# Rescheduling of the final residual add on the Vector engine in the `finish` phase

A Trainium2 kernel in raw Bass, reviewed for correctness before it was run.

## The reference

~~~python
import numpy as np
import jax
import jax.numpy as jnp
def _softmax(x, axis=-1):
    return jax.nn.softmax(x, axis=axis)
def _gelu(x):
    return jax.nn.gelu(x, approximate=True)
def _silu(x):
    return jax.nn.silu(x)
def _sigmoid(x):
    return jax.nn.sigmoid(x)
def _layernorm(x, axis=-1, eps=1e-05):
    m = jnp.mean(x, axis=axis, keepdims=True)
    v = jnp.var(x, axis=axis, keepdims=True)
    return (x - m) / jnp.sqrt(v + eps)
def _scatter_add(tgt, idx, src, axis=0):
    return tgt.at[idx].add(src)
def _segment_sum(src, seg, n):
    return jax.ops.segment_sum(src, seg, n)
kernel_name = 'mk_adaln_d1_jaxref_r4_faec64'
def setup_inputs(seed: int=0):
    np.random.seed(seed)
    _w = jnp.asarray
    def _L0_attn_setup():
        import jax, jax.numpy as jnp
        import numpy as np
        Q_H, KV_H, DIM = (32, 8, 1024)
        HEAD_DIM = DIM // Q_H
        FACTOR = Q_H // KV_H
        BS, SL = (2, 512)
        key = jax.random.key(seed)
        ks = jax.random.split(key, 9)
        s_in = 1.0 / np.sqrt(DIM)
        x = jax.random.normal(ks[0], (BS, SL, DIM), dtype=jnp.float32)
        wq_w = jax.random.uniform(ks[1], (DIM, Q_H * HEAD_DIM), jnp.float32, -s_in, s_in)
        wq_b = jax.random.uniform(ks[2], (Q_H * HEAD_DIM,), jnp.float32, -s_in, s_in)
        wk_w = jax.random.uniform(ks[3], (DIM, KV_H * HEAD_DIM), jnp.float32, -s_in, s_in)
        wk_b = jax.random.uniform(ks[4], (KV_H * HEAD_DIM,), jnp.float32, -s_in, s_in)
        wv_w = jax.random.uniform(ks[5], (DIM, KV_H * HEAD_DIM), jnp.float32, -s_in, s_in)
        wv_b = jax.random.uniform(ks[6], (KV_H * HEAD_DIM,), jnp.float32, -s_in, s_in)
        wo_w = jax.random.uniform(ks[7], (DIM, DIM), jnp.float32, -s_in, s_in)
        wo_b = jax.random.uniform(ks[8], (DIM,), jnp.float32, -s_in, s_in)
        return {'x': x, 'wq_w': wq_w, 'wq_b': wq_b, 'wk_w': wk_w, 'wk_b': wk_b, 'wv_w': wv_w, 'wv_b': wv_b, 'wo_w': wo_w, 'wo_b': wo_b}
    _L0_attn_in = _L0_attn_setup()
    def _L0_ffn_setup():
        import jax, jax.numpy as jnp
        import numpy as np
        LORA_SCALE = 16.0 / jnp.sqrt(16.0)
        TOP_K = 2
        key = jax.random.key(seed)
        k1, k2, k3, k4 = jax.random.split(key, 4)
        B_, S, D, O, E, R = (4, 512, 1024, 1024, 4, 16)
        x = jax.random.normal(k1, (B_, S, D), dtype=jnp.float32)
        router_w = jax.random.normal(k2, (E, D), dtype=jnp.float32) * 0.02
        A = jax.random.normal(k3, (E, R, D), dtype=jnp.float32) * 0.02
        B = jax.random.normal(k4, (O,), dtype=jnp.float32)
        B = jax.random.normal(k4, (E, O, R), dtype=jnp.float32) * 0.02
        return {'x': x, 'router_w': router_w, 'A': A, 'B': B}
    _L0_ffn_in = _L0_ffn_setup()
    _L0_c = _w((lambda *s: np.random.randn(*s).astype(np.float32) * 0.05)(4, 1024))
    _L0_wmod = _w((lambda *s: np.random.randn(*s).astype(np.float32) * 0.05)(1024, 6 * 1024) * 1024 ** (-0.5))
    _d = {'L0_attn_x': _L0_attn_in['x'], 'L0_attn_wq_w': _L0_attn_in['wq_w'], 'L0_attn_wq_b': _L0_attn_in['wq_b'], 'L0_attn_wk_w': _L0_attn_in['wk_w'], 'L0_attn_wk_b': _L0_attn_in['wk_b'], 'L0_attn_wv_w': _L0_attn_in['wv_w'], 'L0_attn_wv_b': _L0_attn_in['wv_b'], 'L0_attn_wo_w': _L0_attn_in['wo_w'], 'L0_attn_wo_b': _L0_attn_in['wo_b'], 'L0_ffn_router_w': _L0_ffn_in['router_w'], 'L0_ffn_A': _L0_ffn_in['A'], 'L0_ffn_B': _L0_ffn_in['B'], 'L0_c': _L0_c, 'L0_wmod': _L0_wmod}
    _x0 = _d['L0_attn_x']
    _d['L0_attn_x'] = jax.random.normal(jax.random.fold_in(jax.random.key(seed), 1), (4, 1024, 1024), dtype=_x0.dtype)
    del _x0
    return _d
def reference(L0_attn_x, L0_attn_wq_w, L0_attn_wq_b, L0_attn_wk_w, L0_attn_wk_b, L0_attn_wv_w, L0_attn_wv_b, L0_attn_wo_w, L0_attn_wo_b, L0_ffn_router_w, L0_ffn_A, L0_ffn_B, L0_c, L0_wmod):
    def _L0_attn_ref(x, wq_w, wq_b, wk_w, wk_b, wv_w, wv_b, wo_w, wo_b):
        import jax, jax.numpy as jnp
        import numpy as np
        Q_H, KV_H, DIM = (32, 8, 1024)
        HEAD_DIM = DIM // Q_H
        FACTOR = Q_H // KV_H
        BS, SL = (2, 512)
        bs, sl, _ = x.shape
        q = (x @ wq_w + wq_b).reshape(bs, sl, Q_H, HEAD_DIM)
        k = (x @ wk_w + wk_b).reshape(bs, sl, KV_H, HEAD_DIM)
        v = (x @ wv_w + wv_b).reshape(bs, sl, KV_H, HEAD_DIM)
        qg = q.reshape(bs, sl, KV_H, FACTOR, HEAD_DIM)
        scale = 1.0 / jnp.sqrt(jnp.asarray(HEAD_DIM, x.dtype))
        attn = jnp.einsum('bqhfd,bkhd->bhfqk', qg, k) * scale
        att = jax.nn.softmax(attn, axis=-1)
        a = jnp.einsum('bhfqk,bkhd->bqhfd', att, v)
        a = a.reshape(bs, sl, DIM)
        return a @ wo_w + wo_b
    def _L0_ffn_ref(x, router_w, A, B):
        import jax, jax.numpy as jnp
        import numpy as np
        LORA_SCALE = 16.0 / jnp.sqrt(16.0)
        TOP_K = 2
        D = x.shape[-1]
        flat = x.reshape(-1, D)
        logits = flat @ router_w.T
        topk_vals, topk_idx = jax.lax.top_k(logits, TOP_K)
        sparse = jnp.full_like(logits, -jnp.inf)
        rows = jnp.arange(logits.shape[0])[:, None]
        sparse = sparse.at[rows, topk_idx].set(topk_vals)
        gates = jax.nn.softmax(sparse, axis=-1)
        mid = jnp.einsum('tf,erf->ter', flat, A)
        all_deltas = jnp.einsum('ter,eor->teo', mid, B) * LORA_SCALE
        delta = jnp.einsum('te,teo->to', gates, all_deltas)
        return delta.reshape(*x.shape[:-1], -1)
    x = L0_attn_x
    mod = (_silu(L0_c) @ L0_wmod).reshape(L0_c.shape[0], 6, 1, -1)
    sa, ca, ga, sb, cb, gb = (mod[:, 0], mod[:, 1], mod[:, 2], mod[:, 3], mod[:, 4], mod[:, 5])
    ga = (2 * (ga >= 0) - 1) * jnp.maximum(jnp.abs(ga), 0.25)
    gb = (2 * (gb >= 0) - 1) * jnp.maximum(jnp.abs(gb), 0.25)
    h = _layernorm(x, axis=-1) * (1 + ca) + sa
    x = x + ga * _L0_attn_ref(h, L0_attn_wq_w, L0_attn_wq_b, L0_attn_wk_w, L0_attn_wk_b, L0_attn_wv_w, L0_attn_wv_b, L0_attn_wo_w, L0_attn_wo_b)
    h = _layernorm(x, axis=-1) * (1 + cb) + sb
    x = x + gb * _L0_ffn_ref(h, L0_ffn_router_w, L0_ffn_A, L0_ffn_B)
    return x
_drawn_inputs = setup_inputs
def setup_inputs(seed=0):
    import zlib
    import numpy as np
    out = dict(_drawn_inputs(seed))
    spreads = {}
    factors = {'L0_attn_wq_w': 8.0,
     'L0_attn_wq_b': 8.0,
     'L0_attn_wk_w': 8.0,
     'L0_attn_wk_b': 64.0,
     'L0_attn_wv_w': 8.0,
     'L0_attn_wv_b': 8.0,
     'L0_attn_wo_w': 8.0,
     'L0_attn_wo_b': 64.0,
     'L0_ffn_router_w': 8.0,
     'L0_ffn_A': 7.579,
     'L0_ffn_B': 7.582}
    for name, (base, spread) in spreads.items():
        noise = np.random.default_rng([zlib.crc32(name.encode()), seed]).standard_normal(out[name].shape)
        drawn = base * np.exp(spread * noise) if base else spread * noise
        out[name] = jnp.asarray(drawn.astype(out[name].dtype))
    for name, factor in factors.items():
        out[name] = (out[name] * factor).astype(out[name].dtype)
    return out
~~~

## The kernel before

This version passed the check below.

Parts that the change does not touch are left out, as marked.

~~~python
from contextlib import ExitStack
import concourse.bass as bass
from concourse import mybir
ALU = mybir.AluOpType
ACT = mybir.ActivationFunctionType
F32 = mybir.dt.float32
F32R = mybir.dt.float32r
BF16 = mybir.dt.bfloat16
AX_X = mybir.AxisListType.X
P = 128
EPS = 1e-5
GATE_FLOOR = 0.25
def is_int(i, value):
    return isinstance(i, int) and i == value
def adaln_block(nc, x, w_q, w_k, w_v, w_o, b_q, b_k, b_v, b_o, lora_in, lora_out, c_t, w_mod, ident_in, earlier_in, out):
    NTOK, D = x.shape
    NB = c_t.shape[2]
    S = NTOK // NB
    KT = D // P
    NKV = w_k.shape[1]
    HD = 32
    REP = D // NKV
    G = NKV // HD
    E = 4
    R = lora_out.shape[0] // E
    BLK = 512
    NBLK = NTOK // BLK
    KVT = NKV // P
    assert S == 2 * BLK and REP * HD == P and KT == 8 and NBLK == 8 and G == 8
    NIT = NB * G
    q_hi_d = nc.dram_tensor("q_hi_d", (NIT, P, S), F32, kind="Internal").ap()
    q_lo_d = nc.dram_tensor("q_lo_d", (NIT, P, S), F32, kind="Internal").ap()
    k_hi_d = nc.dram_tensor("k_hi_d", (NIT * HD, S), F32, kind="Internal").ap()
    k_lo_d = nc.dram_tensor("k_lo_d", (NIT * HD, S), F32, kind="Internal").ap()
    v_d = nc.dram_tensor("v_d", (NIT, P, S // P, HD), F32, kind="Internal").ap()
    att_d = nc.dram_tensor("att_d", (NIT, P, S), F32, kind="Internal").ap()
    mod_raw_d = nc.dram_tensor("mod_raw_d", (4, NB, D), F32, kind="Internal").ap()
    mod_gate_d = nc.dram_tensor("mod_gate_d", (4, NB, D), F32, kind="Internal").ap()
    with ExitStack() as whole:
        def keep(name, shape, dt):
            return whole.enter_context(nc.sbuf_tensor(name, shape, dt))
# ... lines 42 to 48 left out
def project(nc, x, w_q, w_k, w_v, b_q, b_k, b_v, c_t, w_mod, ident_in, ident,
            q_hi_d, q_lo_d, k_hi_d, k_lo_d, v_d, mod_raw_d, mod_gate_d):
    NTOK, D = x.shape
    NB = c_t.shape[2]
    KT = D // P
    NKV = w_k.shape[1]
    KVT = NKV // P
    HD = 32
    G = NKV // HD
    NW = D + 2 * NKV
    BLK = 512
    HALF = 256
    HT = HALF // P
    QG, KG, VG = KT, KVT, BLK // P
    NG = QG + KG + VG
    QK = QG + KG
    SLOTS = 4
    MOD_CHUNKS = 2 * KT
    W_CHUNKS = 2 * KT
    OBANKS = 4
    NBLK = NTOK // BLK
    PREPARE = {-1: [("fetch", 0)], 0: [("stats", 0)], 1: [("norm", 0)], 2: [("turn", 0, 0), ("turn", 0, 1)],
# ... lines 71 to 74 left out
    MODULATE = {-1: [("rows", 0)], 3: [("mod", 0), ("rows", 1)], 11: [("mod", 1)]}
    FIRST = [("stats", 0), ("norm", 0), ("stats", 1), ("norm", 1), ("shift",)]
# ... lines 77 to 101 left out
    with ExitStack() as ctx:
        def sb(name, shape, dt):
            return ctx.enter_context(nc.sbuf_tensor(name, shape, dt))
        def sem(name):
            return ctx.enter_context(nc.semaphore(name))
# ... lines 107 to 132 left out
        t_ps = ctx.enter_context(nc.psum_tensor("t_ps", [P, 2, 512], F32))
        o_ps = ctx.enter_context(nc.psum_tensor("o_ps", [P, OBANKS, 512], F32))
        m_ps = ctx.enter_context(nc.psum_tensor("m_ps", [P, 512], F32))
# ... lines 136 to 169 left out
        with nc.Block() as block:
# ... lines 171 to 317 left out
            def _(dve):
                nc.vector.memset(eps[:, :], EPS)
                dve.wait_ge(c_exp, 1)
                nc.vector.tensor_scalar(cr[:, :, :], ce[:, :, :], 1.0, None, ALU.add).then_inc(c_step, 1)
                dve.wait_ge(c_step, 1)
                nc.vector.reciprocal(ce[:, :, :], cr[:, :, :]).then_inc(c_step, 1)
# ... lines 324 to 328 left out
                def do(i, b, par, evs, vec):
                    for ev in evs:
# ... lines 331 to 356 left out
                        elif ev[0] == "shift":
# ... lines 358 to 363 left out
                            nc.vector.tensor_scalar(scale1[:, :, :].rearrange("p (j c) b -> p j c b", j=2),
                                                    m[:, 1, :, :, :, 0], 1.0, None, ALU.add).then_inc(mod_step, 1)
                            dve.wait_ge(mod_step, 3)
                        elif ev[0] == "w" and ev[1] < KT:
# ... lines 368 to 372 left out
                        elif ev[0] == "turn":
# ... lines 374 to 380 left out
                            nc.vector.tensor_scalar(h_f[:, bank, :], t_ps[:, bank, 0:HALF],
                                                    scale1[:, kt, bass.ds(at, 1)], shift[:, kt, bass.ds(at, 1)],
                                                    ALU.mult, ALU.add).then_inc(h_ready, 1)
                        elif ev[0] == "group":
                            g = ev[1]
                            dve.wait_ge(o_ready, i * NG + (g + 1))
                            bank = (par * NG + g) % OBANKS
                            if g < QK:
                                if not (is_int(i, 0) and g < 2):
                                    dve.wait_ge(o_lo_done, i * QK + (g - 1))
                                nc.vector.tensor_scalar(o_f[:, g % 2, :], o_ps[:, bank, :], bias_qk[:, g:g + 1],
                                                        None, ALU.add).then_inc(o_taken, 1)
                            else:
                                v = g - QK
                                dve.wait_ge(v_out[v % 2], i * (16 * VG // 2) + 16 * (v // 2))
                                nc.vector.tensor_tensor(v_f[:, v % 2, :], o_ps[:, bank, 0:NKV], bias_v[:, :],
                                                        ALU.add).then_inc(o_taken, 1)
                        elif ev == ("mod", 1):
                            dve.wait_ge(stage_used, vec * (2 * SLOTS) + (MOD_CHUNKS + 2 * SLOTS))
# ... lines 400 to 409 left out
                            dve.wait_ge(row_step, vec * 3 + 3)
                            nc.vector.tensor_tensor(mgate[:, :], mmax[:, :], mmin[:, :], ALU.add).then_inc(row_ready, 1)
                do(-1, -1, 1, FIRST, None)
                blocks(dve, do)
# ... lines 414 to 495 left out
def attend(nc, w_o, ident, wo_hi, wo_lo, q_hi_d, q_lo_d, k_hi_d, k_lo_d, v_d, att_d):
    NIT, _, S = q_hi_d.shape
    HD = 32
    REP = P // HD
    KT = w_o.shape[0] // P
    D = w_o.shape[1]
    SCALE = float(HD) ** -0.5
    QW = 512
    NQW = S // QW
    HEADS = REP // NQW
    NPAIR = NIT * REP // HEADS
    NKT = S // P
    STEPS = NKT
    TILES = STEPS * REP
    STACK = 3 * HD
    ROWS = STACK + 3
    QR = 4
    SUMMED = 6
    SUMS = SUMMED - 1
    RAWS = NKT - SUMMED
    LATE_DEN = 3
    DIVIDE = 4
    PIECES = 4
    assert KT == NKT
    LATE = 3
# ... lines 521 to 526 left out
    NRING = len(ring)
    NS = HEADS * NKT
    assert NRING % 2 == 0
    AHEAD = 8
# ... lines 531 to 548 left out
    with ExitStack() as ctx:
        def sb(name, shape, dt):
            return ctx.enter_context(nc.sbuf_tensor(name, shape, dt))
        def ps(name, shape):
            return ctx.enter_context(nc.psum_tensor(name, shape, F32))
        def sem(name):
            return ctx.enter_context(nc.semaphore(name))
# ... lines 556 to 612 left out
        with nc.Block() as block:
# ... lines 614 to 662 left out
            def _(pool):
# ... lines 664 to 670 left out
                def do(pair, slot, it):
                    total = p_sum[:, slot % 2, :, :]
                    for kt in range(1, SUMMED):
# ... lines 674 to 678 left out
                        else:
                            pool.wait_ge(sum_done, pair * SUMS + (kt - 1))
                            before = total
                        nc.gpsimd.tensor_tensor(total, before, p_t[:, kt, :, :], ALU.add).then_inc(sum_done, 1)
                pairs(pool, do)
            @block.scalar
# ... lines 685 to 875 left out
def finish(nc, x, b_o, lora_in, lora_out, earlier_in, ident, wo_hi, wo_lo, att_d, mod_raw_d, mod_gate_d, out):
    NTOK, D = x.shape
    KT = D // P
    NB = mod_raw_d.shape[1]
    G = att_d.shape[0] // NB
    E = 4
    ER = lora_out.shape[0]
    R = ER // E
    LORA_SCALE = 4.0
    NT = NTOK // P
    TPB = NT // NB
    HW = 512
    XR = 4
    with ExitStack() as ctx:
        def sb(name, shape, dt):
            return ctx.enter_context(nc.sbuf_tensor(name, shape, dt))
        def ps(name, shape):
            return ctx.enter_context(nc.psum_tensor(name, shape, F32))
        def sem(name):
            return ctx.enter_context(nc.semaphore(name))
# ... lines 896 to 935 left out
        MID_T = slice(P, 2 * P)
        bo_in = sem("bo_in")
        mod_in = sem("mod_in")
        ga_in = sem("ga_in")
        lora_loaded = sem("lora_loaded")
        LORA_LOADS = 16 * (4 + NB)
        mod_ready = sem("mod_ready")
        up_step = sem("up_step")
        consts = sem("consts2")
        mod_turned = sem("mod_turned")
        a_in = [sem(f"a_in{u}") for u in range(2)]
        x_in = [sem(f"x_in{u}") for u in range(4)]
        a_hi_done = sem("a_hi_done")
        a_lo_done = sem("a_lo_done")
        o_ready = sem("o2_ready")
        o_taken = sem("o2_taken")
        x1_ready = sem("x1_ready")
        ln_step = sem("ln2_step")
        var_done = sem("var_done")
        std_done = sem("std2_done")
        xn_ready = sem("xn2_ready")
        waited = sem("waited2")
        waited_pe = sem("waited_pe")
        turned = sem("turned2")
        h_ready = sem("h2_ready")
        mid_ready = sem("mid_ready")
        r_step = sem("r_step")
        low_ready = sem("low_ready")
        ex_done = sem("ex_done")
        gmid_ready = sem("gmid_ready")
        gmid_turned = sem("gmid_turned")
        gmid_taken = sem("gmid_taken")
        gmid_lo_done = sem("gmid_lo_done")
        d_ready = sem("d_ready")
        y_ready = sem("y_ready")
        y_out = [sem(f"y_out{u}") for u in range(XR)]
        def slots(eng, do):
            for t in range(TPB):
                do(t, 0, t)
            with eng.Fori(1, NB) as b:
                for t in range(TPB):
                    do(b * TPB + t, b, t)
            for t in range(LAG):
                do(NT + t, NB, t)
        LAG = 4
        def tile_of(slot, b, t, lag):
            if isinstance(slot, int) and not 0 <= slot - lag < NT:
                return None
            return slot - lag, (b if t >= lag else b - 1), (t - lag) % TPB
        def batch(table, b):
            return table[:, bass.ds(b, 1), :].rearrange("p b n -> p (b n)")
        with nc.Block() as block:
            @block.sync
            def _(sp):
                for u in range(XR):
                    sp.sem_inc(y_out[u], 16)
                def tables(slot):
                    if slot == 0:
                        sp.dma_start(bo[:, :], b_o[0, :].partition_broadcast(P)).then_inc(bo_in, 16)
                    if slot == 1:
                        for v in range(2):
                            sp.dma_start(mod_rows[:, v, :], mod_raw_d[1 + v].rearrange("b (k p) -> (b k) p", p=P))\
                              .then_inc(mod_in, 16)
                        for b in range(NB):
                            sp.dma_start(ga[:, b, :], mod_gate_d[0, b, :].partition_broadcast(P)).then_inc(ga_in, 16)
                    if slot == 2:
                        sp.dma_start(down[:, :, :], lora_in).then_inc(lora_loaded, 16)
                        sp.dma_start(earlier[:, :, :], earlier_in).then_inc(lora_loaded, 16)
                        for n in range(2):
                            sp.dma_start(up_w[n * ER:(n + 1) * ER, :], lora_out).then_inc(lora_loaded, 16)
                        for b in range(NB):
                            sp.dma_start(up_hi[:, b, :].bitcast(F32), mod_gate_d[3, b, :].partition_broadcast(2 * ER))\
                              .then_inc(lora_loaded, 16)
                def do(slot, b, t):
                    now = tile_of(slot, b, t, 0)
                    if now:
                        T, b, t = now
                        u = t % 2
                        if not (is_int(T, 0) or is_int(T, 1)):
                            sp.wait_ge(a_lo_done, T - 1)
                        src = att_d.rearrange("i p s -> (i p) s")[bass.ds(b * (G * P), G * P), t * P:(t + 1) * P]
                        sp.dma_start(a_f[:, u, :, :], src.rearrange("(k p) s -> p k s", p=P)).then_inc(a_in[u], 16)
                        if not (isinstance(T, int) and T < 4):
                            sp.wait_ge(x1_ready, T - 3)
                        sp.dma_start(x_sb[:, t % 4, :], x[bass.ds(T * P, P), :]).then_inc(x_in[t % 4], 16)
                def both(slot, b, t):
                    do(slot, b, t)
                    if isinstance(slot, int):
                        tables(slot)
                    old = tile_of(slot, b, t, LAG)
                    if old:
                        T, _, t = old
                        sp.wait_ge(y_ready, T * 2 + 2)
                        sp.dma_start(out[bass.ds(T * P, P), :], x1[:, t % XR, :]).then_inc(y_out[t % XR], 16)
                slots(sp, both)
                for u in range(XR):
                    sp.wait_ge(y_out[u], 16 * NT // XR + 16)
            @block.gpsimd
            def _(pool):
                def do(slot, b, t):
                    now = tile_of(slot, b, t, 0)
                    if now:
                        T, b, t = now
                        u = t % 2
                        pool.wait_ge(a_hi_done, T + 1)
                        nc.gpsimd.tensor_tensor(a_lo[:, u, :, :], a_f[:, u, :, :], a_hi[:, u, :, :].bitcast(F32),
                                                ALU.subtract).then_inc(a_lo_done, 1)
                    if is_int(slot, 2):
                        pool.wait_ge(lora_loaded, LORA_LOADS)
                        nc.gpsimd.tensor_scalar(up_w[:, :], up_w[:, :], LORA_SCALE, None, ALU.mult)\
                          .then_inc(up_step, 1)
                        pool.wait_ge(up_step, 1)
                        nc.gpsimd.memset(up_lo[ER:2 * ER, :, :].bitcast(F32), 0.0).then_inc(up_step, 1)
                        pool.wait_ge(up_step, 2)
                    if isinstance(slot, int) and 2 <= slot < 2 + NB:
                        bb = slot - 2
                        nc.gpsimd.tensor_tensor(up_f[:, :], up_hi[:, bb, :].bitcast(F32), up_w[:, :], ALU.mult)\
                          .then_inc(up_step, 1)
                        pool.wait_ge(up_step, 3 * bb + 3)
                        nc.gpsimd.tensor_copy(up_hi[:, bb, :], up_f[:, :]).then_inc(up_step, 1)
                        pool.wait_ge(up_step, 3 * bb + 4)
                        nc.gpsimd.tensor_tensor(up_lo[0:ER, bb, :], up_f[0:ER, :], up_hi[0:ER, bb, :].bitcast(F32),
                                                ALU.subtract).then_inc(up_step, 1)
                        pool.wait_ge(up_step, 3 * bb + 5)
                slots(pool, do)
            @block.scalar
            def _(act):
                def do(slot, b, t):
                    now = tile_of(slot, b, t, 0)
                    if now:
                        T, _, tt = now
                        u = tt % 2
                        act.wait_ge(a_in[u], (T - u) * 8 + 16)
                        if not (is_int(T, 0) or is_int(T, 1)):
                            act.wait_ge(o_ready, T * 2 - 2)
                        nc.scalar.copy(a_hi[:, u, :, :], a_f[:, u, :, :]).then_inc(a_hi_done, 1)
                    now = tile_of(slot, b, t, 2)
                    if now:
                        act.wait_ge(var_done, now[0] + 1)
                        nc.scalar.activation(std[:, :], mv[:, 1:2], ACT.Sqrt, bias=eps[:, 0:1]).then_inc(std_done, 1)
                    now = tile_of(slot, b, t, 3)
                    if now:
                        act.wait_ge(low_ready, now[0] + 1)
                        nc.scalar.activation(ex[:, :], low[:, :], ACT.Exp).then_inc(ex_done, 1)
                    now = tile_of(slot, b, t, 2)
                    if now:
                        T, bb, tt = now
                        act.wait_ge(mod_ready, 1)
                        act.wait_ge(turned, T + 1)
                        for kt in range(KT):
                            last = nc.scalar.activation(h_t[:, tt % 2, kt, :], t_ps[:, kt * P:(kt + 1) * P],
                                                        ACT.Identity, bias=batch(shift2, bb)[:, kt:kt + 1],
                                                        scale=batch(scale2, bb)[:, kt:kt + 1])
                        last.then_inc(h_ready, 1)
                    now = tile_of(slot, b, t, 3)
                    if now:
                        T, _, tt = now
                        act.wait_ge(gmid_turned, T + 1)
                        if not is_int(T, 0):
                            act.wait_ge(gmid_lo_done, T)
                        nc.scalar.copy(gmid_t[:, tt % 2, :], g_ps[:, MID_T])
                        nc.scalar.copy(gmid_f[ER:2 * ER, :], g_ps[ER:2 * ER, MID_T]).then_inc(gmid_taken, 1)
                act.wait_ge(consts, 1)
                slots(act, do)
            @block.vector
            def _(dve):
                nc.vector.memset(eps[:, :], EPS).then_inc(consts, 1)
                dve.wait_ge(bo_in, 16)
                dve.wait_ge(mod_turned, 1)
                nc.vector.tensor_copy(shift2[:, :, :].rearrange("p b k -> p (b k)"), t_ps[:, 0:NB * KT])
                nc.vector.tensor_scalar(scale2[:, :, :].rearrange("p b k -> p (b k)"), t_ps[:, P:P + NB * KT],
                                        1.0, None, ALU.add).then_inc(mod_ready, 1)
                dve.wait_ge(ga_in, 16 * NB)
                def do(slot, b, t):
                    now = tile_of(slot, b, t, 2)
                    if now:
                        T, bb, tt = now
                        xs = x1[:, tt % XR, :]
                        if not (isinstance(T, int) and T < XR):
                            dve.wait_ge(y_out[tt % XR], (T - tt % XR) * (16 // XR) + 16)
                        dve.wait_ge(o_ready, T * 2 + 2)
                        nc.vector.tensor_tensor(xs, o_ps[:, tt % 2, :], bo[:, :], ALU.add).then_inc(o_taken, 1)
                        dve.wait_ge(o_taken, T + 1)
                        nc.vector.tensor_tensor(xs, xs, batch(ga, bb), ALU.mult).then_inc(ln_step, 1)
                        dve.wait_ge(ln_step, T * 3 + 1)
                        dve.wait_ge(x_in[tt % 4], (T - tt % 4) * 4 + 16)
                        nc.vector.tensor_tensor(xs, xs, x_sb[:, tt % 4, :], ALU.add).then_inc(x1_ready, 1)
                        dve.wait_ge(x1_ready, T + 1)
                        for c in range(2):
                            last = nc.vector.bn_stats(stats[:, c, :], xs[:, c * HW:(c + 1) * HW])
                        last.then_inc(ln_step, 1)
                        dve.wait_ge(ln_step, T * 3 + 2)
                        dve.sem_inc(waited, 1)
                        nc.vector.bn_aggr(mv[:, :], stats[:, :, :].rearrange("p c s -> p (c s)")).then_inc(var_done, 1)
                        dve.wait_ge(std_done, T + 1)
                        nc.vector.reciprocal(rstd[:, :], std[:, :]).then_inc(ln_step, 1)
                        dve.wait_ge(ln_step, T * 3 + 3)
                        if not is_int(T, 0):
                            dve.wait_ge(turned, T)
                        nc.vector.tensor_scalar(xn[:, :], xs, mv[:, 0:1], rstd[:, :], ALU.subtract, ALU.mult)\
                          .then_inc(xn_ready, 1)
                    last_one = tile_of(slot, b, t, 4)
                    if last_one:
                        T, _, tt = last_one
                        dve.wait_ge(gmid_taken, T + 1)
                        nc.vector.tensor_tensor(gmid_t[ER:2 * ER, tt % 2, :], gmid_f[ER:2 * ER, :],
                                                gmid_t[ER:2 * ER, tt % 2, :].bitcast(F32), ALU.subtract)\
                          .then_inc(gmid_lo_done, 1)
                    mids = tile_of(slot, b, t, 3)
                    if mids:
                        T = mids[0]
                        at = [0]
                        if is_int(T, 0):
                            dve.wait_ge(lora_loaded, LORA_LOADS)
                        def step(ins):
                            at[0] += 1
                            ins.then_inc(r_step, 1)
                            dve.wait_ge(r_step, T * STEPS + at[0])
                        STEPS = 9
                        dve.wait_ge(mid_ready, T + 1)
                        step(nc.vector.tensor_copy(mid[:, :], g_ps[:, 0:ER + E]))
                        logit = mid[:, ER:ER + E]
                        rows = logit.unsqueeze(2).broadcast_to([P, E, E])
                        cols = logit.unsqueeze(1).broadcast_to([P, E, E])
                        nc.vector.tensor_tensor(above[:, :, :], cols, rows, ALU.is_gt)
                        nc.vector.tensor_tensor(tied[:, :, :], cols, rows, ALU.is_equal)
                        step(nc.vector.tensor_reduce(top[:, :], logit, AX_X, ALU.max))
                        nc.vector.tensor_scalar(low[:, :], logit, top[:, 0:1], None, ALU.subtract).then_inc(low_ready, 1)
                        step(nc.vector.tensor_tensor(tied[:, :, :], tied[:, :, :], earlier[:, :, :], ALU.mult))
                        step(nc.vector.tensor_tensor(above[:, :, :], above[:, :, :], tied[:, :, :], ALU.add))
                        step(nc.vector.tensor_reduce(rank[:, :], above[:, :, :], AX_X, ALU.add))
                    now = tile_of(slot, b, t, 4)
                    if now:
                        add(now, 0)
                    if mids:
                        dve.wait_ge(ex_done, T + 1)
                        step(nc.vector.scalar_tensor_tensor(wts[:, :], rank[:, :], 2.0, ex[:, :], ALU.is_lt, ALU.mult))
                        step(nc.vector.reduce_sum(total[:, :], wts[:, :], AX_X))
                        step(nc.vector.reciprocal(top[:, :], total[:, :]))
                        step(nc.vector.tensor_scalar(gate[:, :], wts[:, :], top[:, 0:1], None, ALU.mult))
                        assert at[0] == STEPS
                        if not is_int(T, 0):
                            dve.wait_ge(gmid_turned, T)
                        for n in range(2):
                            last = nc.vector.tensor_tensor(gmid[:, n, :].rearrange("p (e r) -> p e r", e=E),
                                                           mid[:, 0:ER].rearrange("p (e r) -> p e r", e=E),
                                                           gate[:, :].unsqueeze(2).broadcast_to([P, E, R]), ALU.mult)
                        last.then_inc(gmid_ready, 1)
                    if now:
                        add(now, 1)
                def add(now, half):
                    T, _, tt = now
                    cols = slice(half * HW, (half + 1) * HW)
                    dve.wait_ge(d_ready, T * 2 + (half + 1))
                    nc.vector.tensor_tensor(x1[:, tt % XR, cols], d_ps[:, :], x1[:, tt % XR, cols], ALU.add)\
                      .then_inc(y_ready, 1)
                slots(dve, do)
            @block.tensor
            def _(pe):
                def project_half(now, half):
                    T, _, tt = now
                    cols = slice(half * HW, (half + 1) * HW)
                    u = tt % 2
                    if half == 0:
                        pe.wait_ge(a_lo_done, T + 1)
                        if not (is_int(T, 0) or is_int(T, 1)):
                            pe.wait_ge(o_taken, T - 1)
                    for k in range(KT):
                        for n, (a, w) in enumerate(((a_hi, wo_hi), (a_hi, wo_lo), (a_lo, wo_hi))):
                            last = nc.tensor.matmul(o_ps[:, u, cols], a[:, u, k, :], w[:, k, cols],
                                                    start=(k == 0 and n == 0), stop=(k == KT - 1 and n == 2))
                    last.then_inc(o_ready, 1)
                def experts_half(now, half):
                    T, bb, tt = now
                    if half == 0:
                        if is_int(T, 0):
                            pe.wait_ge(up_step, 5)
                        if is_int(tt, TPB - 1) and isinstance(T, int):
                            pe.wait_ge(up_step, 3 * NB + 2)
                        pe.wait_ge(gmid_lo_done, T + 1)
                    if not (is_int(T, 0) and half == 0):
                        pe.wait_ge(y_ready, T * 2 + half)
                    pe.sem_inc(waited_pe, 1)
                    for n, table in enumerate((up_hi, up_lo)):
                        last = nc.tensor.matmul(d_ps[:, :], gmid_t[:, tt % 2, :],
                                                batch(table, bb)[:, half * HW:(half + 1) * HW],
                                                start=n == 0, stop=n == 1)
                    last.then_inc(d_ready, 1)
                def do(slot, b, t):
                    proj, turn, mids, add = (tile_of(slot, b, t, lag) for lag in (1, 2, 3, 4))
                    if proj:
                        project_half(proj, 0)
                        if is_int(proj[0], 0):
                            pe.wait_ge(mod_in, 32)
                            for v in range(2):
                                last = nc.tensor.transpose(t_ps[:, v * P:v * P + NB * KT], mod_rows[:, v, :],
                                                           ident[0:NB * KT, 0:NB * KT])
                            last.then_inc(mod_turned, 1)
                    if mids:
                        T, _, tt = mids
                        if is_int(T, 0):
                            pe.wait_ge(lora_loaded, LORA_LOADS)
                        pe.wait_ge(h_ready, T + 1)
                        if not is_int(T, 0):
                            pe.wait_ge(gmid_taken, T)
                        for k in range(KT):
                            last = nc.tensor.matmul(g_ps[:, 0:P], h_t[:, tt % 2, k, :], down[:, k, :],
                                                    start=k == 0, stop=k == KT - 1)
                        last.then_inc(mid_ready, 1)
                    if add:
                        experts_half(add, 0)
                    if proj:
                        project_half(proj, 1)
                    if turn:
                        T = turn[0]
                        if is_int(T, 0):
                            pe.wait_ge(mod_ready, 1)
                        pe.wait_ge(xn_ready, T + 1)
                        if not is_int(T, 0):
                            pe.wait_ge(h_ready, T)
                        for k in range(KT):
                            last = nc.tensor.transpose(t_ps[:, k * P:(k + 1) * P], xn[:, k * P:(k + 1) * P], ident[:, :])
                        last.then_inc(turned, 1)
                    if mids:
                        T = mids[0]
                        pe.wait_ge(mod_ready, 1)
                        pe.wait_ge(gmid_ready, T + 1)
                        nc.tensor.transpose(g_ps[:, MID_T], gmid[:, :, :].rearrange("p n r -> p (n r)"), ident[:, :])\
                          .then_inc(gmid_turned, 1)
                    if add:
                        experts_half(add, 1)
                slots(pe, do)
def kernel(L0_attn_x, L0_attn_wq_w, L0_attn_wq_b, L0_attn_wk_w, L0_attn_wk_b, L0_attn_wv_w, L0_attn_wv_b,
           L0_attn_wo_w, L0_attn_wo_b, L0_ffn_router_w, L0_ffn_A, L0_ffn_B, L0_c, L0_wmod):
    import numpy as np
    import concourse.bacc as bacc
    from concourse.bass_utils import run_bass_kernel_spmd
    def tiles(a):
        return np.ascontiguousarray(a.reshape(-1, P, a.shape[-1]).transpose(1, 0, 2))
    x = np.asarray(L0_attn_x)
    bsz, s, d = x.shape
    lora_a, router, lora_b = np.asarray(L0_ffn_A), np.asarray(L0_ffn_router_w), np.asarray(L0_ffn_B)
    e, r, _ = lora_a.shape
    down = np.zeros((d, P), np.float32)
    down[:, :e * r] = lora_a.reshape(e * r, d).T
    down[:, e * r:e * r + e] = router.T
    arrays = {
        "x": np.ascontiguousarray(x.reshape(bsz * s, d)),
        "w_q": np.asarray(L0_attn_wq_w), "w_k": np.asarray(L0_attn_wk_w), "w_v": np.asarray(L0_attn_wv_w),
        "w_o": np.asarray(L0_attn_wo_w),
        "b_q": np.ascontiguousarray(np.asarray(L0_attn_wq_b).reshape(-1, P).T),
        "b_k": np.ascontiguousarray(np.asarray(L0_attn_wk_b).reshape(-1, P).T),
        "b_v": np.asarray(L0_attn_wv_b),
        "b_o": np.asarray(L0_attn_wo_b).reshape(1, d),
        "lora_in": tiles(down),
        "lora_out": np.ascontiguousarray(lora_b.transpose(0, 2, 1).reshape(e * r, d)),
        "c_t": tiles(np.asarray(L0_c).T),
        "w_mod": np.asarray(L0_wmod),
        "ident_in": np.eye(P, dtype=np.float32),
        "earlier_in": np.ascontiguousarray(np.broadcast_to(np.tril(np.ones((e, e), np.float32), -1), (P, e, e))),
    }
    nc = bacc.Bacc("TRN2", target_bir_lowering=False, num_devices=1)
    args = {n: nc.dram_tensor(n, a.shape, mybir.dt.from_np(a.dtype), kind="ExternalInput").ap()
            for n, a in arrays.items()}
    out = nc.dram_tensor("out", (bsz * s, d), F32, kind="ExternalOutput").ap()
    adaln_block(nc, **args, out=out)
    r = run_bass_kernel_spmd(nc, [arrays], core_ids=[0])
    return r.results[0]["out"].reshape(bsz, s, d)
~~~

## The change

At the end of each slot the Vector engine used to wait for the Tensor engine's last expert product before it could begin the next tile's layer norm. The change moves the second half of the residual add one slot later, behind the next tile's `xn`, so that layer norm work covers the expert matmul. One trailing `add` after the slot loop handles the last tile. The per-tile order of the two halves, and so the counting of `y_ready`, is kept.

~~~diff
--- before.py
+++ after.py
@@ -1133,8 +1133,11 @@
                         if not is_int(T, 0):
                             dve.wait_ge(turned, T)
                         nc.vector.tensor_scalar(xn[:, :], xs, mv[:, 0:1], rstd[:, :], ALU.subtract, ALU.mult)\
                           .then_inc(xn_ready, 1)
+                    late = tile_of(slot, b, t, 5)
+                    if late:
+                        add(late, 1)
                     last_one = tile_of(slot, b, t, 4)
                     if last_one:
                         T, _, tt = last_one
                         dve.wait_ge(gmid_taken, T + 1)
@@ -1180,17 +1183,16 @@
                             last = nc.vector.tensor_tensor(gmid[:, n, :].rearrange("p (e r) -> p e r", e=E),
                                                            mid[:, 0:ER].rearrange("p (e r) -> p e r", e=E),
                                                            gate[:, :].unsqueeze(2).broadcast_to([P, E, R]), ALU.mult)
                         last.then_inc(gmid_ready, 1)
-                    if now:
-                        add(now, 1)
                 def add(now, half):
                     T, _, tt = now
                     cols = slice(half * HW, (half + 1) * HW)
                     dve.wait_ge(d_ready, T * 2 + (half + 1))
                     nc.vector.tensor_tensor(x1[:, tt % XR, cols], d_ps[:, :], x1[:, tt % XR, cols], ALU.add)\
                       .then_inc(y_ready, 1)
                 slots(dve, do)
+                add((NT - 1, NB - 1, TPB - 1), 1)
             @block.tensor
             def _(pe):
                 def project_half(now, half):
                     T, _, tt = now
~~~

## The check

The check is the build for the chip, then a run in the instruction-level simulator with its race detector on. The run must end, and the outputs must be finite and agree with the reference within bounds. The ways it can end:

A. it passes
B. a data race: two accesses to the same memory (SBUF, PSUM or DRAM) that nothing orders, a PSUM bank conflict among them
C. a semaphore race: a wait that different increments can meet, or an increment or clear that is not ordered with a wait and can change what the wait sees
D. deadlock or hang: instructions wait on each other for ever, whether the build finds the cycle, the simulator stops, or the run times out
E. NaN or inf turns up in an output or on the way
F. wrong values: finite, but they differ from the reference by more than the check allows
G. a read of memory that was never written or still holds another tile's data, or an access out of bounds
H. the build refuses the kernel: no space, an operand or instruction that the hardware rules do not allow, or a check of the builder such as low-precision accumulation
I. the chip stops the program with an error

## The review, before the run

Only the Vector stream of `finish` changes, so the questions are who consumes `y_ready`, and what the Vector engine must now get past before it raises it.

**Coverage and indices.** NT=32, TPB=8, NB=4, and the slots run 0..35. `tile_of(slot, b, t, 5)` yields tiles 0..30 over slots 5..35. The trailing `add((NT - 1, NB - 1, TPB - 1), 1)` does tile 31. For t<5 the batch is b-1 and the tile index is (t-5)%8, which is right in the loop and in the tail. Every half is added exactly once.

**Count order of `y_ready`.** Slot s now does add(s-5,1) and then add(s-4,0). The sequence is still (0,0),(0,1),(1,0),…, so values 2T+1 and 2T+2 keep their meaning. Safe.

**`d_ps`, one PSUM buffer.** PE writes it in `experts_half`, behind `pe.wait_ge(y_ready, T * 2 + half)`. The Vector engine reads it behind `d_ready`. Half 0 of tile s-4 needs add(s-5,1). That add now sits earlier in Vector slot s than add(s-4,0), so there is no PE/Vector cycle and no bank conflict.

**`x1` ring, XR=4.** Tile s-2 is written in slot s behind `y_out` for tile s-6, whose second half is added in slot s-1. Tile s-5 occupies a different ring entry. No overwrite.

**`gmid_t`, `xn`, `h_t`, `t_ps`.** Their waits are untouched, and the moved add touches none of them.

**SP and ACT.** This place deserves the least trust. In each slot SP runs `do` (the loads of tile `slot`), and only afterwards handles the old tile at lag 4: `sp.wait_ge(y_ready, T * 2 + 2)`. The store in SP slot s-1 therefore waits for add(s-5,1), and the load of tile s comes after that wait on the same in-order queue. Previously the Vector engine did that add at the end of its own slot s-1. Now it does it in slot s, behind the whole layer norm of tile s-2, which includes `dve.wait_ge(std_done, T + 1)`.

`std_done` comes from ACT slot s. There the Sqrt stands after `act.wait_ge(a_in[u], (T - u) * 8 + 16)` and the `a_hi` copy for tile s. That wait needs the load of tile s, which SP has not issued.

With numbers, at the first occurrence (s=5):
- SP slot 4 loads tile 4, then waits for `y_ready >= 2` before storing tile 0.
- `y_ready` is 1, from add(0,0) in Vector slot 4. The second increment is add(0,1), now in Vector slot 5.
- Vector slot 5 first processes tile 3 and stops at `std_done >= 4`.
- `std_done` is 3. The fourth increment is ACT slot 5's Sqrt for tile 3.
- ACT slot 5 first waits for `a_in[1] >= (5-1)*8+16 = 48`. Tiles 1 and 3 have given 32.
- The remaining 16 come from the load of tile 5 in SP slot 5, behind SP's wait for `y_ready >= 2`.

The cycle closes: SP → Vector → ACT → SP. No other engine increments `y_ready`, `std_done` or `a_in[1]`. Slots 0..7 are unrolled, so program order on each engine is exactly this. PE cannot break it, because it stalls too: `experts_half` for tile 1 needs `y_ready >= 2`.

In the old code add(0,1) sat at the end of Vector slot 4. It needed only ACT slot 4 and PE slot 4, whose loads SP had already issued, so no cycle existed.

**Earlier failure?** Tiles 0 to 2 pass through layer norm as before. No operand, shape, dtype or allocation changes, so a build refusal or an uninitialised read has no source. Numerics are the same operations on the same data.

Chances: A 3%, B 1%, C 1%, D 93%, E 0%, F 1%, G 0%, H 1%, I 0%.

Forecast: D.

## The result

The version deadlocked.

~~~text
DeadlockException: Deadlock detected!
simulate(): machine quiescent with 10 timeline(s) still parked — deadlock:
  core 0 I-10295: parked on SemWait { wait: SyncWait { sync_type: semaphore, id: 202, ant_name: Some("y_ready"), wait_mode: sem_ge_imm, wait_value: Some(2), wait_reg: None }, receive_overhead_ns: 0 }
  core 0 I-10579: parked on SemWait { wait: SyncWait { sync_type: semaphore, id: 180, ant_name: Some("a_hi_done"), wait_mode: sem_ge_imm, wait_value: Some(6), wait_reg: None }, receive_overhead_ns: 35 }
  core 0 I-10580: parked on DeviceAcquire { device: Engine { engine: Pool, component: WAIT_STAGE }, role: OTHER, parts: DeviceParts { mask: 65535, mode: 0 } }
  core 0 I-10582: parked on DeviceAcquire { device: Engine { engine: Pool, component: WAIT_STAGE }, role: OTHER, parts: DeviceParts { mask: 65535, mode: 0 } }
  core 0 I-10584: parked on DeviceAcquire { device: Engine { engine: Pool, component: WAIT_STAGE }, role: OTHER, parts: DeviceParts { mask: 65535, mode: 0 } }
  core 0 I-10586: parked on DeviceAcquire { device: Engine { engine: Pool, component: WAIT_STAGE }, role: OTHER, parts: DeviceParts { mask: 65535, mode: 0 } }
  core 0 I-10695: parked on SemWait { wait: SyncWait { sync_type: semaphore, id: 175, ant_name: Some("a_in1"), wait_mode: sem_ge_imm, wait_value: Some(48), wait_reg: None }, receive_overhead_ns: 4 }
  core 0 I-11289: parked on SemWait { wait: SyncWait { sync_type: semaphore, id: 187, ant_name: Some("std2_done"), wait_mode: sem_ge_imm, wait_value: Some(4), wait_reg: None }, receive_overhead_ns: 7 }
  core 0 I-11291: parked on DeviceAcquire { device: Engine { engine: DVE, component: WAIT_STAGE }, role: OTHER, parts: DeviceParts { mask: 65535, mode: 0 } }
  core 0 I-12624: parked on SemWait { wait: SyncWait { sync_type: semaphore, id: 200, ant_name: Some("gmid_lo_done"), wait_mode: sem_ge_imm, wait_value: Some(2), wait_reg: None }, receive_overhead_ns: 12 }
  Core 0: ACT waits for SP, SP waits for DVE, DVE waits for ACT.
  The program has branches, so an instruction said to be still to come may never run.
  Core 0: ACT is stuck at I-10695 (EventSemaphore, just before kernel.py:1071): a_in1 (Sem175) is 32 and must be >= 48. SP I-10297 (DMACopy, kernel.py:1017) would add 16, but comes 1 instruction after I-10295, where SP is stuck; 5 more instructions would add to it.
  Core 0: SP is stuck at I-10295 (DMACopy, kernel.py:1029): y_ready (Sem202) is 1 and must be >= 2. DVE I-11294 (TensorTensor, kernel.py:1191) would add 1, but comes 3 instructions after I-11289, where DVE is stuck; 30 more instructions would add to it.
[cut]
~~~

## The repair

A later version passed the same check. Against the failing version:

~~~diff
--- before.py
+++ after.py
@@ -1016,24 +1016,27 @@
                         src = att_d.rearrange("i p s -> (i p) s")[bass.ds(b * (G * P), G * P), t * P:(t + 1) * P]
                         sp.dma_start(a_f[:, u, :, :], src.rearrange("(k p) s -> p k s", p=P)).then_inc(a_in[u], 16)
                         if not (isinstance(T, int) and T < 4):
                             sp.wait_ge(x1_ready, T - 3)
                         sp.dma_start(x_sb[:, t % 4, :], x[bass.ds(T * P, P), :]).then_inc(x_in[t % 4], 16)
                 def both(slot, b, t):
                     do(slot, b, t)
                     if isinstance(slot, int):
                         tables(slot)
-                    old = tile_of(slot, b, t, LAG)
+                    old = tile_of(slot, b, t, LAG + 1)
                     if old:
-                        T, _, t = old
-                        sp.wait_ge(y_ready, T * 2 + 2)
-                        sp.dma_start(out[bass.ds(T * P, P), :], x1[:, t % XR, :]).then_inc(y_out[t % XR], 16)
+                        store(old)
+                def store(old):
+                    T, _, t = old
+                    sp.wait_ge(y_ready, T * 2 + 2)
+                    sp.dma_start(out[bass.ds(T * P, P), :], x1[:, t % XR, :]).then_inc(y_out[t % XR], 16)
                 slots(sp, both)
+                store((NT - 1, NB - 1, TPB - 1))
                 for u in range(XR):
                     sp.wait_ge(y_out[u], 16 * NT // XR + 16)
             @block.gpsimd
             def _(pool):
                 def do(slot, b, t):
                     now = tile_of(slot, b, t, 0)
                     if now:
                         T, b, t = now
                         u = t % 2
~~~

## Why

The change moves the second half of each tile's residual add to the next Vector slot and places it after that slot's layer norm. The SP queue still waits for that add in the earlier slot, ahead of a load that ACT awaits before the Sqrt that the later slot's layer norm needs.

Code order on the three engines of the cycle, with slots 0 to 7 unrolled by `for t in range(TPB): do(t, 0, t)`:

- SP, slot 4: `do` issues the loads of tile 4. Then `tile_of(slot, b, t, LAG)` yields tile 0, and `sp.wait_ge(y_ready, T * 2 + 2)` asks for 2. The load of tile 5 belongs to slot 5 and stands after that wait.
- ACT, slot 5: `act.wait_ge(a_in[u], (T - u) * 8 + 16)` with T=5, u=1 asks for 48. The `a_hi` copy comes next, and the Sqrt of tile 3, which raises `std_done` to 4, comes after it.
- Vector, slot 5: the layer norm of tile 3 contains `dve.wait_ge(std_done, T + 1)`, which asks for 4. The new `add(late, 1)` for tile 0 comes after it.

By then `y_ready` is 1, from the first half of tile 0 in Vector slot 4. Its second increment is the moved add. `a_in[1]` is 32, from tiles 1 and 3, and the missing 16 come from the load of tile 5.

So SP waits for Vector, Vector for ACT, and ACT for SP. The tool prints the same three waits: `y_ready (Sem202) is 1 and must be >= 2`, `std2_done` with wait value 4, and `a_in1 (Sem175) is 32 and must be >= 48`. It places the load 1 instruction after SP's stuck store and the add 3 instructions after Vector's stuck one.

Pool and PE are victims. Pool waits for `a_hi_done` 6, the copy that ACT has not reached. PE waits for `gmid_lo_done` 2, which Vector would raise in slot 5 after the moved add.

In the passing version the second half of tile 0 closed Vector slot 4. Of ACT and SP, the layer norm before it needed nothing later than ACT's slot 4 and the load of tile 4, which SP issues before its wait.

The repair's working line is `old = tile_of(slot, b, t, LAG + 1)`. SP slot 5 now issues the load of tile 5 first and only then waits for tile 0's `y_ready`. `a_in[1]` reaches 48, ACT runs the Sqrt, Vector gets past `std_done`, and the add raises `y_ready` to 2. No wait was removed or weakened: the cycle is broken by the new order on SP.

`store((NT - 1, NB - 1, TPB - 1))` goes with the longer lag. The slots end at 35, so lag 5 reaches only tile 30. Without the trailing call tile 31 would not be stored, and the closing wait on `y_out[3]` for 144 would stop at 16 + 7·16 = 128. Putting the body into `store` only lets both places call it.

The later store leaves the `x1` ring with an order. Vector slot s waits on `y_out` for tile s-6, which SP now stores in slot s-1, after an add made in Vector slot s-1. That slack is one slot shorter than before and still acyclic, and the repaired version passed.

The evidence does not show whether the repaired schedule is faster than the first version.

## On a chip

It would hang on a chip as well: the code's own semaphore waits form the cycle, and no timing satisfies them. The Trainium skill's "DMA: Bandwidth & Descriptors" says a semaphore wait for a DMA happens on the issuing sequencer before dispatch, so SP's blocked store holds back the next load, and "Debugging Trainium Hangs" lists unsatisfiable semaphore waits among the causes of kernel hangs. No chip run is shown.

## The review in hindsight

The forecast was right, and the cycle it names matches the tool's in every semaphore value that the tool prints for it. The deciding step was to follow the consumer of `y_ready` on another engine: "The store in SP slot s-1 therefore waits for add(s-5,1), and the load of tile s comes after that wait on the same in-order queue." Working it out at s=5 gave the tool's numbers 2, 4 and 48.

One side remark is true but names a later wait than the one PE reached. It says PE stalls because "`experts_half` for tile 1 needs `y_ready >= 2`". In `experts_half` the line `pe.wait_ge(gmid_lo_done, T + 1)` stands before the `y_ready` wait, and the tool shows PE parked there, at value 2. The conclusion that PE stalls too is unaffected.

## What to carry to other kernels

When a producer moves to a later slot of a software pipeline, list every engine that waits on its semaphore and see what else stands behind that wait in the same queue. Here a store's wait held back the next load, and ACT's wait for that load stood ahead of the Sqrt needed by the work now placed ahead of the producer. Keeping the order and count of the increments is not enough: count out the first slot where the new lag bites, engine by engine. The repair here moved the consumer by the same lag and gave it the same trailing call for the last tile; after such a move, check again the ring of buffers that the consumer frees.
